# A change to a kernel

A Trainium2 kernel in Tile. Each change is traced through the code before it is run; then its result is given, and at the end why.

## The inputs

The reference program's inputs, by name, type and shape:

~~~text
x: float32 [4, 512, 512]
ctx_512: float32 [4, 512, 128]
g_xattn: float32 [2]
g_ffn: float32 [2]
L0_xattn_Wq: float32 [128, 128]
L0_xattn_Wk: float32 [128, 128]
L0_xattn_gamma_raw: float32 []
L0_ffn_w_gate: float32 [2048, 512]
L0_ffn_w_up: float32 [2048, 512]
L0_ffn_w_down: float32 [512, 2048]
L1_xattn_Wq: float32 [2048, 512]
L1_xattn_w_kc_q: float32 [16, 128, 384]
L1_xattn_w_kc_kv: float32 [16, 128, 128]
L1_xattn_W_qr: float32 [16, 384, 64]
L1_xattn_W_kr: float32 [16, 128, 64]
L1_xattn_Wo: float32 [512, 2048]
L1_ffn_w_norm: float32 [512]
L1_ffn_w_gv: float32 [4096, 512]
L1_ffn_w_out: float32 [512, 2048]
~~~

## The kernel

This version passes the check below.

~~~python
import math
from contextlib import ExitStack
import concourse.bass as bass
import concourse.tile as tile
from concourse import mybir
from concourse.masks import make_identity
from concourse._compat import with_exitstack
F32 = mybir.dt.float32
BF = mybir.dt.bfloat16
AF = mybir.ActivationFunctionType
ALU = mybir.AluOpType
AX = mybir.AxisListType
P = 128
B, S, D = 4, 512, 512
NT = S // P
NC = D // P
FF = 2048
NF = FF // P
DC = 128
NH = 16
DQ = 384
TOPK = max(1, int(S * 0.3))
SIM_SCALE = 1.0 / (math.sqrt(32.0) * 4.0)
EPS = 1e-5
MAGIC = 12582912.0
GONE = -3.0e38
F8 = mybir.dt.float8e4
@with_exitstack
def flamingo_kernel(
    ctx: ExitStack,
    tc: tile.TileContext,
    x, cx, cxT, g_x, g_f, gamma_raw,
    wq0T, wk0T, gateT, upT, downT,
    wqh, wkcq, wkckv, wqr, wkr, woT,
    w_norm, gvT, outT,
    had, cosq, sinq, cosk, sink,
    out,
):
    nc = tc.nc
    const = ctx.enter_context(tc.tile_pool(name="const", bufs=1))
    small = ctx.enter_context(tc.tile_pool(name="small", bufs=4))
    xp = ctx.enter_context(tc.tile_pool(name="xp", bufs=8))
    dram = ctx.enter_context(tc.tile_pool(name="dram", bufs=1, space=bass.MemoryType.DRAM))
    bp = ctx.enter_context(tc.tile_pool(name="bg", bufs=1))
    hp = ctx.enter_context(tc.tile_pool(name="heads", bufs=2))
    wp = ctx.enter_context(tc.tile_pool(name="attn", bufs=2))
    ps = ctx.enter_context(tc.tile_pool(name="ps", bufs=4, space=bass.MemoryType.PSUM))
    pst = ctx.enter_context(tc.tile_pool(name="pst", bufs=2, space=bass.MemoryType.PSUM))
    psb = ctx.enter_context(tc.tile_pool(name="psb", bufs=2, space=bass.MemoryType.PSUM))
    def mm_ps(name):
        return ps.tile([P, 512], F32, tag="mm", name=name)
    def tr_ps(name):
        return pst.tile([P, 4, P], F32, tag="tr", name=name)
    alone = [True]
    turn_of = {"tr": 0, "big": 0, "front": 0}
    def mine(kind, every):
        turn_of[kind] += 1
        return not alone[0] or turn_of[kind] % every == 0
    def bg_ps(name):
        return psb.tile([P, 512], F32, tag="bg", name=name)
    def gate_ps(name):
        return mm_ps(name) if alone[0] else bg_ps(name)
    def bg_tr(name, dt=F32):
        if mine("tr", 4):
            return psb.tile([P, 4, P], dt, tag="bg", name=name)
        return pst.tile([P, 4, P], dt, tag="tr", name=name)
    def two_k(tag, bufs, name):
        return bp.tile([P, 512], F32, tag=tag, name=name, bufs=bufs)
    def front_t(name):
        if mine("front", 2):
            return two_k("front", 3, name)
        return wp.tile([P, 512], F32, tag="pp", name=name, bufs=7)
    def gate_t(name):
        if alone[0]:
            return wp.tile([P, 512], F32, tag="ro", name=name, bufs=7)
        return two_k("gate", 2, name)
    def back_t(name):
        return two_k("back", 2, name)
    def big(name):
        turn_of["big"] += 1
        if not alone[0] or turn_of["big"] % 5 in (1, 3, 0):
            return bp.tile([P, FF], F32, tag="big", name=name, bufs=3)
        t = wp.tile([P, NT, S], F32, tag="pT", name=name)
        return t.rearrange("p j s -> p (j s)")
    ident = const.tile([P, P], F32, tag="ident", name="ident")
    make_identity(nc, ident)
    identb = const.tile([P, P], BF, tag="identb", name="identb")
    nc.vector.tensor_copy(identb, ident)
    ones = const.tile([P, P], F32, tag="ones", name="ones")
    nc.vector.memset(ones, 1.0)
    magic = const.tile([P, 2], F32, tag="magic", name="magic")
    nc.vector.memset(magic[:, 0:1], MAGIC)
    nc.vector.memset(magic[:, 1:2], -MAGIC)
    had_sb = const.tile([P, P], F32, tag="had", name="had_sb")
    nc.scalar.dma_start(had_sb, had)
    wqk = const.tile([P, 2, DC], F32, tag="wqk", name="wqk")
    nc.scalar.dma_start(wqk[:, 0, :], wq0T)
    nc.scalar.dma_start(wqk[:, 1, :], wk0T)
    cos_q = const.tile([P, 3, S], F32, tag="cosq", name="cos_q")
    sin_q = const.tile([P, 3, S], F32, tag="sinq", name="sin_q")
    gx_raw = const.tile([P, 5], F32, tag="graw", name="gx_raw")
    nc.scalar.dma_start(gx_raw[:, 0:2], g_x.partition_broadcast(P))
    nc.scalar.dma_start(gx_raw[:, 2:4], g_f.partition_broadcast(P))
    nc.scalar.dma_start(gx_raw[:, 4:5], gamma_raw.partition_broadcast(P))
    gt = const.tile([P, 4], F32, tag="gt", name="gt")
    nc.scalar.activation(gt, gx_raw[:, 0:4], AF.Tanh)
    tgx0, tgx1, tgf0, tgf1 = (gt[:, i : i + 1] for i in range(4))
    gam = const.tile([P, 1], F32, tag="gam", name="gam")
    nc.scalar.activation(gam, gx_raw[:, 4:5], AF.Sigmoid)
    c_keep = const.tile([P, 1], F32, tag="ck", name="c_keep")
    nc.vector.tensor_scalar(c_keep, gam, -1.0, 1.0, ALU.mult, ALU.add)
    nc.vector.tensor_tensor(c_keep, c_keep, tgx0, ALU.mult)
    c_new = const.tile([P, 1], F32, tag="cn", name="c_new")
    nc.vector.tensor_scalar(c_new, gam, 0.5, tgx0, ALU.mult, ALU.mult)
    def drain(gen):
        try:
            while True:
                next(gen)
        except StopIteration as e:
            return e.value
    def rsqrt_cols(v, n, name):
        w = small.tile([P, n], F32, tag="rs_w", name=f"w_{name}")
        r = small.tile([P, n], F32, tag="rs_r", name=f"r_{name}")
        t = small.tile([P, n], F32, tag="rs_t", name=f"t_{name}")
        nc.vector.tensor_scalar(w, v, EPS, None, ALU.add)
        nc.scalar.activation(t, w, AF.Sqrt)
        nc.vector.reciprocal(r, t)
        nc.vector.tensor_tensor(t, r, r, ALU.mult)
        nc.vector.tensor_tensor(t, t, w, ALU.mult)
        nc.vector.tensor_scalar(t, t, -0.5, 1.5, ALU.mult, ALU.add)
        nc.vector.tensor_tensor(r, r, t, ALU.mult)
        return r
    def ln_stats(tiles, name):
        k = len(tiles)
        st = small.tile([P, k, 6], F32, tag=f"ln_st{k}", name=f"st_{name}")
        mv = small.tile([P, k, 2], F32, tag=f"ln_mv{k}", name=f"mv_{name}")
        for j, t in enumerate(tiles):
            nc.vector.bn_stats(st[:, j, :], t)
            nc.vector.bn_aggr(mv[:, j, :], st[:, j, :])
        return mv, rsqrt_cols(mv[:, :, 1], k, name)
    def ln_tile(dst, src, j, mv, r):
        nc.vector.tensor_scalar(
            dst, src, mv[:, j, 0:1], r[:, j : j + 1], ALU.subtract, ALU.mult
        )
    def scales(amax, mul, name):
        m = small.tile([P, 1], F32, tag="as_m", name=f"m_{name}")
        nc.vector.tensor_scalar(m, amax, mul, EPS, ALU.mult, ALU.max)
        sc = small.tile([P, 1], F32, tag="as_s", name=f"s_{name}")
        nc.vector.reciprocal(sc, m)
        nc.vector.tensor_scalar(sc, sc, 127.0, mul, ALU.mult, ALU.mult)
        return m, sc
    def turned(src, dst, n, name):
        for k in range(n):
            pt = bg_tr(f"ptq_{name}_{k}", BF)
            for c in range(4):
                nc.tensor.transpose(pt[:, c, :], src[:, (4 * k + c) * P : (4 * k + c + 1) * P], identb)
            nc.scalar.copy(dst[:, 4 * k : 4 * k + 4, :], pt)
    def unmagic(dst, src):
        if alone[0]:
            nc.scalar.activation(dst, src, AF.Identity, bias=magic[:, 1:2])
        else:
            nc.vector.tensor_scalar(dst, src, MAGIC, None, ALU.subtract)
    marks = {}
    def ternary(specs, names, hold):
        found = []
        def piece(src, inner, i, name):
            t = big(f"{name}{i}")
            marks["load"] = nc.sync.dma_start(
                t if inner == 1 else t.rearrange("p (c o) -> p c o", c=inner), src(i)
            )
            return t
        for (src, inner, n, dst, count), name in zip(specs, names):
            acc = small.tile([P, n], F32, tag=f"wacc{n}", name=f"acc_{name}")
            held = []
            for i in range(n):
                t = piece(src, inner, i, f"sa_{name}")
                held.append(t)
                junk = bp.tile([P, FF], BF, tag="q", name=f"ja_{name}{i}") if hold else t
                nc.scalar.activation(junk, t, AF.Abs, accum_out=acc[:, i : i + 1])
                yield 4.0
            tot = small.tile([P, 1], F32, tag="wtot", name=f"tot_{name}")
            nc.vector.tensor_reduce(tot, acc, AX.X, ALU.add)
            pt = bg_ps(f"pt_{name}")
            marks["sum"] = nc.tensor.matmul(pt[:, 0:1], ones, tot, start=True, stop=True)
            sc = const.tile([P, 1], F32, tag=f"ws_{name}", name=f"ws_{name}")
            nc.vector.tensor_scalar(sc, pt[:, 0:1], 1.0 / count, EPS, ALU.mult, ALU.max)
            inv = const.tile([P, 1], F32, tag=f"wi_{name}", name=f"wi_{name}")
            nc.vector.reciprocal(inv, sc)
            found.append(sc)
            for i in range(n):
                t = held[i] if hold else piece(src, inner, i, f"sb_{name}")
                nc.scalar.activation(t, t, AF.Identity, scale=inv, bias=magic[:, 0:1])
                marks["sign"] = nc.scalar.activation(
                    dst(i), t, AF.Sign, bias=magic[:, 1:2], saturate=False
                )
                yield 4.0
        return found
    def feed_weights(first, name):
        wa = bp.tile([P, NC, 2 * FF], F8, tag="wa", name=f"wa_{name}")
        wd = bp.tile([P, NF, D], F8, tag="wd", name=f"wd_{name}")
        down = (downT if first else outT).rearrange("(t c p) o -> t p c o", p=P, c=4)
        last = (
            lambda i: down[i], 4, NF // 4,
            lambda i: wd[:, 4 * i : 4 * i + 4, :].rearrange("p c o -> p (c o)"), FF * D,
        )
        if first:
            rows = lambda w: (lambda i: w[i * P : (i + 1) * P, :])
            specs = [
                (rows(gateT), 1, NC, lambda i: wa[:, i, FF:], FF * D),
                (rows(upT), 1, NC, lambda i: wa[:, i, :FF], FF * D),
                last,
            ]
            sg, su, sd = yield from ternary(specs, [f"{name}g", f"{name}u", f"{name}d"], True)
        else:
            part = lambda i: slice((i % 2) * FF, (i % 2 + 1) * FF)
            specs = [
                (
                    lambda i: gvT[(i // 2) * P : (i // 2 + 1) * P, part(i)], 1, 2 * NC,
                    lambda i: wa[:, i // 2, part(i)], 2 * FF * D,
                ),
                last,
            ]
            sg, sd = yield from ternary(specs, [f"{name}v", f"{name}d"], False)
            su = sg
        gd = const.tile([P, 1], F32, tag=f"gd_{name}", name=f"gd_{name}")
        nc.vector.tensor_tensor(gd, sd, tgf0 if first else tgf1, ALU.mult)
        return wa, wd, sg, su, gd
    def woven(*gens):
        live = list(gens)
        while live:
            for gen in list(live):
                try:
                    yield next(gen)
                except StopIteration:
                    live.remove(gen)
    def gated(u, zq, wa, dg, y):
        for o in range(4):
            pg = gate_ps(f"pg_{u}_{o}")
            pu = gate_ps(f"pu_{u}_{o}")
            for pw, at in ((pg, FF + o * 512), (pu, o * 512)):
                for c in range(NC):
                    nc.tensor.matmul(
                        pw, zq[:, c, :], wa[:, c, at : at + 512],
                        start=(c == 0), stop=(c == NC - 1),
                    )
            sg = gate_t(f"sg_{u}_{o}")
            nc.scalar.activation(sg, pg, AF.Silu, scale=dg)
            nc.vector.tensor_tensor(y[:, o * 512 : (o + 1) * 512], sg, pu, ALU.mult)
            yield 0.9
    reached = []
    def tiles(name, ready, wa, back, spread):
        def gate(j):
            zq, dg, du = ready[j]
            y = big(f"ya_{name}_{j}")
            return gated(f"{name}_{j}", zq, wa, dg, y), back(j, y, du)
        def go(gen, parts):
            for _ in range(parts):
                next(gen, None)
        if not alone[0]:
            last = iter(())
            for j in range(NT):
                if j == 2:
                    reached.append(name)
                front, behind = gate(j)
                yield from woven(front, last)
                last = behind
            yield from last
            return
        front, cur = gate(0)
        drain(front)
        last = None
        for j in range(NT):
            front, after = gate(j + 1) if j + 1 < NT else (iter(()), None)
            for k in range(8 if spread else 4):
                if spread:
                    go(cur, 1)
                if k % 2 == 0 or not spread:
                    go(front, 1)
                yield 0.0
            if spread:
                if last:
                    go(last, 4)
                go(cur, 4)
            else:
                go(cur, 4)
            if last:
                drain(last)
            last, cur = cur, after
        drain(last)
        yield 0.0
    def projected(u, z, mul, wd, gd, last):
        parts = 4 if alone[0] and last else 1
        amax = small.tile([P, 1], F32, tag="amax", name=f"amaxh_{u}")
        width = FF // parts
        part = lambda t, k: t[:, k * width : (k + 1) * width]
        if parts > 1:
            am = small.tile([P, parts], F32, tag="amp", name=f"amp_{u}", bufs=1)
            for k in range(parts):
                nc.vector.tensor_reduce(
                    am[:, k : k + 1], part(z, k), AX.X, ALU.max, apply_absolute_value=True
                )
            nc.vector.tensor_reduce(amax, am, AX.X, ALU.max)
        else:
            nc.vector.tensor_reduce(amax, z, AX.X, ALU.max, apply_absolute_value=True)
        yield 2.3
        m, sc = scales(amax, mul, f"h{u}")
        q = bp.tile([P, FF], BF, tag="q", name=f"q_{u}")
        if parts == 1:
            nc.vector.tensor_scalar(z, z, sc, MAGIC, ALU.mult, ALU.add)
            yield 1.9
            unmagic(q, z)
            yield 1.3
        else:
            for k in range(parts):
                nc.vector.tensor_scalar(part(z, k), part(z, k), sc, MAGIC, ALU.mult, ALU.add)
                unmagic(part(q, k), part(z, k))
            yield 1.6
            yield 1.6
        zT = bp.tile([P, NF, P], BF, tag="zT", name=f"zT_{u}")
        turned(q, zT, 4, f"h{u}")
        col = small.tile([P, 1], F32, tag="cols", name=f"col_{u}")
        nc.vector.tensor_scalar(col, m, 1.0 / 127.0, gd, ALU.mult, ALU.mult)
        yield 0.4
        pd = bg_ps(f"pd_{u}")
        for c in range(NF):
            nc.tensor.matmul(
                pd, zT[:, c, :], wd[:, c, :], start=(c == 0), stop=(c == NF - 1)
            )
        return pd, col
    xs = {}
    FILL = 800
    def adjacency(b):
        cT = front_t(f"cT_{b}")
        nc.sync.dma_start(cT, cxT[:, b * S : (b + 1) * S])
        proj = []
        for i in range(2):
            pq = bg_ps(f"pq_{b}_{i}")
            nc.tensor.matmul(pq, wqk[:, i, :], cT, start=True, stop=True)
            t = bp.tile([P, S], F32, tag=f"qk{i}", name=f"qk{i}_{b}")
            nc.scalar.copy(t, pq)
            proj.append(t)
        qT, kT = proj
        if alone[0]:
            adj = hp.tile([P, NT, S], F32, tag="hT", name=f"adj_{b}", bufs=1)
        else:
            adj = big(f"adj_{b}").rearrange("p (j s) -> p j s", j=NT)
        rounds = (TOPK + 7) // 8
        at = (TOPK - 1) % 8
        for two in range(0, NT, 2):
            if two == (0 if alone[0] else NT - 2):
                for k in range(NT):
                    t = xp.tile([P, D], F32, tag="x", name=f"x{b}_{k}")
                    nc.sync.dma_start(t, x[(b * NT + k) * P : (b * NT + k + 1) * P, :])
                    xs[b, k] = t
            pair = range(two, two + 2)
            sims, works, m8 = {}, {}, {}
            for j in pair:
                i = f"{b}_{j}"
                psim = bg_ps(f"psim_{i}")
                nc.tensor.matmul(psim, qT[:, j * P : (j + 1) * P], kT, start=True, stop=True)
                sims[j] = gate_t(f"sim_{i}")
                nc.scalar.activation(sims[j], psim, AF.Copy, scale=SIM_SCALE)
                works[j] = back_t(f"work_{i}")
            cur = dict(sims)
            for r in range(rounds):
                with tc.high_priority(offset=-FILL):
                    for j in pair:
                        m8[j] = small.tile([P, 8], F32, tag="m8", name=f"m8_{b}_{j}_{r}")
                        nc.vector.max(m8[j], cur[j])
                yield 1.3
                with tc.high_priority(offset=-FILL):
                    if r < rounds - 1:
                        for j in pair:
                            nc.vector.match_replace(works[j], m8[j], cur[j], GONE)
                            cur[j] = works[j]
                yield 1.4
            for j in pair:
                sg = front_t(f"sig_{b}_{j}")
                nc.scalar.activation(sg, sims[j], AF.Sigmoid)
                nc.vector.scalar_tensor_tensor(
                    adj[:, j, :], sims[j], m8[j][:, at : at + 1], sg, ALU.is_ge, ALU.mult
                )
        mv, r = ln_stats([xs[b, j] for j in range(NT)], f"a{b}")
        kr = small.tile([P, NT], F32, tag="ckr", name=f"ckr_{b}")
        nc.vector.tensor_scalar(kr, r, c_keep, None, ALU.mult)
        km = small.tile([P, NT], F32, tag="ckm", name=f"ckm_{b}")
        nc.vector.scalar_tensor_tensor(km, mv[:, :, 0], -1.0, kr, ALU.mult, ALU.mult)
        nc.vector.tensor_scalar(kr, kr, 1.0, None, ALU.add)
        yield 5.0
        for j in range(NT):
            i = f"{b}_{j}"
            pt = gate_ps(f"padj_{i}").rearrange("p (k q) -> p k q", k=NT)
            for k in range(NT):
                nc.tensor.transpose(pt[:, k, :], adj[:, k, j * P : (j + 1) * P], ident)
            if alone[0]:
                nc.scalar.activation(
                    xs[b, j], xs[b, j], AF.Identity, bias=km[:, j : j + 1], scale=kr[:, j : j + 1]
                )
            else:
                nc.vector.tensor_scalar(
                    xs[b, j], xs[b, j], kr[:, j : j + 1], km[:, j : j + 1], ALU.mult, ALU.add
                )
            sym = front_t(f"sym_{i}")
            nc.vector.tensor_tensor(sym, adj[:, j, :], pt.rearrange("p k q -> p (k q)"), ALU.add)
            nc.vector.scalar_tensor_tensor(
                xs[b, j], sym, c_new, xs[b, j], ALU.mult, ALU.add
            )
            yield 2.0
    def butterfly(src, dst, pat, parts):
        s4 = src.rearrange(pat, t=2, **parts)
        d4 = dst.rearrange(pat, t=2, **parts)
        return (
            (d4[:, :, 0, :], s4[:, :, 0, :], s4[:, :, 1, :], ALU.add),
            (d4[:, :, 1, :], s4[:, :, 0, :], s4[:, :, 1, :], ALU.subtract),
        )
    def feed0(b, w):
        wa, wd, s_gate, s_up, gd = w
        quick = alone[0]
        if not quick:
            mv, r = ln_stats([xs[b, j] for j in range(NT)], f"f{b}")
            yield 4.5
        ready = []
        for j in range(NT):
            u = f"f{b}_{j}"
            n = front_t(f"n_{u}")
            h = front_t(f"h_{u}")
            if quick:
                mv, r = ln_stats([xs[b, j]], f"f{b}_{j}")
                ln_tile(n, xs[b, j], 0, mv, r)
            else:
                ln_tile(n, xs[b, j], j, mv, r)
            for src, dst, g in ((n, h, 2), (h, n, 1)):
                for args in butterfly(src, dst, "p (g t q) -> p g t q", {"g": g}):
                    (nc.vector if quick else nc.gpsimd).tensor_tensor(*args)
            pt = bg_tr(f"pn_{u}")
            for c in range(NC):
                nc.tensor.transpose(pt[:, c, :], n[:, c * P : (c + 1) * P], ident)
            hT_ = front_t(f"hT_{u}")
            nc.scalar.copy(hT_, pt.rearrange("p c q -> p (c q)"))
            pz = bg_ps(f"pza_{u}")
            for c in range(NC):
                cols = slice(c * P, (c + 1) * P)
                nc.tensor.matmul(pz[:, cols], hT_[:, cols], had_sb, start=True, stop=True)
            amax = small.tile([P, 1], F32, tag="amax", name=f"amaxa_{u}")
            nc.vector.tensor_reduce(amax, pz, AX.X, ALU.max, apply_absolute_value=True)
            yield 1.2
            m, sc = scales(amax, 1.0 / math.sqrt(D), f"a{u}")
            dg = small.tile([P, 1], F32, tag="dg", name=f"dg_{u}", bufs=6)
            nc.vector.tensor_scalar(dg, m, 1.0 / 127.0, s_gate, ALU.mult, ALU.mult)
            du = small.tile([P, 1], F32, tag="du", name=f"du_{u}", bufs=6)
            nc.vector.tensor_scalar(du, m, 1.0 / 127.0, s_up, ALU.mult, ALU.mult)
            nc.vector.tensor_scalar(h, pz, sc, MAGIC, ALU.mult, ALU.add)
            q = bp.tile([P, D], BF, tag="qa", name=f"qa_{u}")
            unmagic(q, h)
            zq = bp.tile([P, NC, P], BF, tag="zq", name=f"zq_{u}", bufs=4)
            turned(q, zq, 1, f"a{u}")
            ready.append((zq, dg, du))
            yield 2.0
        def back(j, ya, du):
            u = f"f{b}_{j}"
            yb = big(f"yb_{u}")
            for src, dst, g in ((ya, yb, 8), (yb, ya, 4), (ya, yb, 2), (yb, ya, 1)):
                for args in butterfly(src, dst, "p (g t q) -> p g t q", {"g": g}):
                    nc.vector.tensor_tensor(*args)
                    yield 1.3
            for k in range(4):
                pt = bg_tr(f"ph_{u}_{k}")
                for c in range(4):
                    at = (4 * k + c) * P
                    nc.tensor.transpose(pt[:, c, :], ya[:, at : at + P], ident)
                hT_ = back_t(f"yT_{u}_{k}")
                nc.scalar.copy(hT_, pt.rearrange("p c q -> p (c q)"))
                pz = bg_ps(f"pzh_{u}_{k}")
                for c in range(4):
                    cols = slice(c * P, (c + 1) * P)
                    nc.tensor.matmul(pz[:, cols], hT_[:, cols], had_sb, start=True, stop=True)
                nc.scalar.activation(
                    yb[:, k * 512 : (k + 1) * 512], pz, AF.Copy, scale=1.0 / math.sqrt(FF)
                )
                yield 0.3
            pd, col = yield from projected(u, yb, du, wd, gd, j == NT - 1)
            nc.vector.scalar_tensor_tensor(xs[b, j], pd, col, xs[b, j], ALU.mult, ALU.add)
            yield 0.8
        yield from tiles(f"f{b}", ready, wa, back, True)
    def feed1(b, w, wn):
        wa, wd, s_gv, _, gd = w
        xr = []
        for j in range(NT):
            if (b, j) in spilled:
                t = xp.tile([P, D], F32, tag="x", name=f"xr{b}_{j}")
                nc.sync.dma_start(t, spilled[b, j])
            else:
                t = xs[b, j]
            xr.append(t)
        mv, r = ln_stats(xr, f"g{b}")
        v = small.tile([P, NT], F32, tag="rms_v", name=f"rv_{b}")
        nc.vector.tensor_tensor(v, r, r, ALU.mult)
        nc.vector.tensor_tensor(v, v, mv[:, :, 1], ALU.mult)
        rr = rsqrt_cols(v, NT, f"rms{b}")
        quick = alone[0]
        if quick:
            cols = small.tile([P, 4, NT], F32, tag="g_cols", name=f"gc_{b}", bufs=1)
            ca, cc, ka, kc = (cols[:, k, :] for k in range(4))
            nc.vector.tensor_tensor(ca, r, rr, ALU.mult)
            nc.vector.scalar_tensor_tensor(cc, mv[:, :, 0], -1.0, ca, ALU.mult, ALU.mult)
        yield 5.5
        ready = []
        for j in range(NT):
            u = f"g{b}_{j}"
            n = front_t(f"n_{u}")
            if quick:
                nc.scalar.activation(
                    n, xr[j], AF.Identity, bias=cc[:, j : j + 1], scale=ca[:, j : j + 1]
                )
                nc.vector.tensor_tensor(n, n, wn, ALU.mult)
            else:
                ln_tile(n, xr[j], j, mv, r)
                nc.vector.scalar_tensor_tensor(xr[j], n, tgf1, xr[j], ALU.mult, ALU.add)
                nc.vector.scalar_tensor_tensor(n, n, rr[:, j : j + 1], wn, ALU.mult, ALU.mult)
            amax = small.tile([P, 1], F32, tag="amax", name=f"amaxg_{u}")
            nc.vector.tensor_reduce(amax, n, AX.X, ALU.max, apply_absolute_value=True)
            yield 2.7
            m, sc = scales(amax, 1.0, f"g{u}")
            du = small.tile([P, 1], F32, tag="du", name=f"du_{u}", bufs=6)
            nc.vector.tensor_scalar(du, m, 1.0 / 127.0, s_gv, ALU.mult, ALU.mult)
            nc.vector.tensor_scalar(n, n, sc, MAGIC, ALU.mult, ALU.add)
            q = bp.tile([P, D], BF, tag="qa", name=f"qa_{u}")
            unmagic(q, n)
            zq = bp.tile([P, NC, P], BF, tag="zq", name=f"zq_{u}", bufs=4)
            turned(q, zq, 1, f"g{u}")
            ready.append((zq, du, du))
            yield 1.8
        if quick:
            nc.vector.tensor_scalar(ka, r, tgf1, None, ALU.mult)
            nc.vector.tensor_tensor(kc, ka, mv[:, :, 0], ALU.mult)
            nc.vector.tensor_scalar(ka, ka, 1.0, None, ALU.add)
        def back(j, y, du):
            u = f"g{b}_{j}"
            if quick:
                nc.vector.tensor_scalar(
                    xr[j], xr[j], ka[:, j : j + 1], kc[:, j : j + 1], ALU.mult, ALU.subtract
                )
            pd, col = yield from projected(u, y, du, wd, gd, j == NT - 1)
            res = back_t(f"res_{u}")
            nc.vector.scalar_tensor_tensor(res, pd, col, xr[j], ALU.mult, ALU.add)
            i = b * NT + j
            nc.sync.dma_start(out[i * P : (i + 1) * P, :], res)
            yield 0.8
        yield from tiles(f"g{b}", ready, wa, back, False)
    NG = NH // 2
    kv, hT = {}, {}
    om_d, kr_d = {}, {}
    spilled = {}
    def ahead():
        cos_k = wp.tile([P, NT, DC], F32, tag="rs", name="cos_k", bufs=3)
        nc.gpsimd.dma_start(cos_k, cosk)
        sin_k = wp.tile([P, NT, DC], F32, tag="rs", name="sin_k", bufs=3)
        nc.gpsimd.dma_start(sin_k, sink)
        kvT = []
        hf = DC // 2
        for b in range(B):
            cb = wp.tile([P, NT, DC], F32, tag="qh", name=f"cb_{b}")
            nc.gpsimd.dma_start(cb, cx[b * S : (b + 1) * S, :].rearrange("(j p) d -> p j d", p=P))
            t = const.tile([P, NT, DC], F32, tag=f"kv{b}", name=f"kv_{b}")
            nc.gpsimd.tensor_tensor(t, cb, cos_k, ALU.mult)
            rt = wp.tile([P, NT, DC], F32, tag="rs", name=f"rt_{b}", bufs=3)
            nc.gpsimd.tensor_tensor(rt[:, :, :hf], cb[:, :, hf:], sin_k[:, :, :hf], ALU.mult)
            nc.gpsimd.tensor_tensor(rt[:, :, hf:], cb[:, :, :hf], sin_k[:, :, hf:], ALU.mult)
            nc.gpsimd.tensor_tensor(t, t, rt, ALU.add)
            kv[b] = t
        yield
        for h in range(NH):
            wv = hp.tile([P, DC], F32, tag="wk", name=f"wv_{h}", bufs=3)
            nc.sync.dma_start(wv, wkckv[h])
            wo = wp.tile([P, D], F32, tag="rs", name=f"wo_{h}", bufs=3)
            nc.sync.dma_start(wo, woT[h])
            po = mm_ps(f"pO_{h}")
            nc.tensor.matmul(po, wv, wo, start=True, stop=True)
            om = wp.tile([P, D], F32, tag="cxo", name=f"oms_{h}", bufs=3)
            nc.scalar.copy(om, po)
            d = dram.tile([P, D], F32, tag=f"om{h}", name=f"omd_{h}")
            nc.gpsimd.dma_start(d, om)
            om_d[h] = d
            yield
        for b in range(B):
            pt = tr_ps(f"pkv_{b}")
            for j in range(NT):
                nc.tensor.transpose(pt[:, j, :], kv[b][:, j, :], ident)
            tT = two_k("gate", 2, f"kvT_{b}") if b < 2 else hp.tile([P, S], F32, tag="om", name=f"kvT_{b}")
            nc.scalar.copy(tT, pt.rearrange("p j q -> p (j q)"))
            kvT.append(tT)
            yield
        for g in range(NG):
            wk = hp.tile([P, P], F32, tag="wk", name=f"wk_{g}", bufs=3)
            nc.sync.dma_start(wk, wkr[g])
            for b in range(B):
                pk = mm_ps(f"pk_{b}_{g}")
                nc.tensor.matmul(pk, wk, kvT[b], start=True, stop=True)
                k = wp.tile([P, S], F32, tag="cxo", name=f"krs_{b}_{g}", bufs=3)
                nc.scalar.copy(k, pk)
                d = dram.tile([P, S], F32, tag=f"kr{b}_{g}", name=f"krd_{b}_{g}")
                nc.gpsimd.dma_start(d, k)
                kr_d[b, g] = d
                yield
    def hidden_T(b):
        mv, r = ln_stats([xs[b, j] for j in range(NT)], f"q{b}")
        t = hp.tile([P, NC, S], F32, tag="hT", name=f"hT_{b}", bufs=1)
        for j in range(NT):
            n = wp.tile([P, D], F32, tag="pp", name=f"nq_{b}_{j}", bufs=7)
            ln_tile(n, xs[b, j], j, mv, r)
            pt = tr_ps(f"phT_{b}_{j}")
            for c in range(NC):
                nc.tensor.transpose(pt[:, c, :], n[:, c * P : (c + 1) * P], ident)
            nc.scalar.copy(t[:, :, j * P : (j + 1) * P], pt)
        hT[b] = t
    def query_weights(b, g):
        u = f"{b}_{g}"
        wqs = []
        for i in range(2):
            wq = hp.tile([P, NC, P], F32, tag="wq", name=f"wq_{u}_{i}")
            nc.sync.dma_start(wq, wqh[2 * g + i])
            wqs.append(wq)
        wc = hp.tile([P, 6 * P], F32, tag="wc", name=f"wc_{u}", bufs=1)
        nc.sync.dma_start(wc, wkcq[g])
        wr = hp.tile([P, 3 * P], F32, tag="wr", name=f"wr_{u}", bufs=1)
        nc.sync.dma_start(wr, wqr[g])
        return wqs, wc, wr
    def out_weights(b, g):
        oms = []
        for h in (2 * g, 2 * g + 1):
            om = hp.tile([P, D], F32, tag="om", name=f"om_{b}_{h}")
            nc.sync.dma_start(om, om_d[h])
            oms.append(om)
        return oms
    def halves(o, lhs, rhs, **flags):
        nc.tensor.matmul(o[64:, :], lhs[1], rhs[1], skip_group_check=True, **flags)
        with tc.high_priority():
            nc.tensor.matmul(o[:64, :], lhs[0], rhs[0], skip_group_check=True, **flags)
    class Pair:
        def __init__(self, b, g):
            self.b, self.g, self.u = b, g, f"{b}_{g}"
            self.qhs, self.ros, self.pps = [], {}, {}
        def head(self, i):
            pq = mm_ps(f"pqh_{self.u}_{i}")
            for c in range(NC):
                nc.tensor.matmul(
                    pq, self.wqs[i][:, c, :], hT[self.b][:, c, :],
                    start=(c == 0), stop=(c == NC - 1),
                )
            qh = wp.tile([P, S], F32, tag="qh", name=f"qh_{self.u}_{i}")
            nc.scalar.copy(qh, pq)
            self.qhs.append(qh)
        def rope(self, i):
            both = []
            for o in range(2):
                pb = mm_ps(f"pb_{self.u}_{i}_{o}")
                at = (2 * i + o) * P
                nc.tensor.matmul(
                    pb, self.wc[:, at : at + P], self.qhs[i if i < 2 else o], start=True, stop=True
                )
                both.append(pb)
            for o in range(2):
                t = o if i < 2 else 2
                ro = wp.tile([P, S], F32, tag="ro", name=f"ro_{self.u}_{i}_{o}", bufs=7)
                rs = wp.tile([P, S], F32, tag="rs", name=f"rs_{self.u}_{i}_{o}", bufs=3)
                nc.vector.tensor_tensor(ro, both[o], cos_q[:, t, :], ALU.mult)
                if i < 2:
                    nc.vector.tensor_tensor(rs, both[1 - o], sin_q[:, t, :], ALU.mult)
                else:
                    for to, fro in ((slice(0, 64), slice(64, P)), (slice(64, P), slice(0, 64))):
                        nc.vector.tensor_tensor(rs[to, :], both[o][fro, :], sin_q[to, t, :], ALU.mult)
                nc.gpsimd.tensor_tensor(ro, ro, rs, ALU.add)
                self.ros[i, o] = ro
        def rotated(self):
            wr, ros, u = self.wr, self.ros, self.u
            self.kr = wp.tile([P, S], F32, tag="kr", name=f"kr_{u}", bufs=1)
            nc.sync.dma_start(self.kr, kr_d[self.b, self.g])
            pr = mm_ps(f"pr_{u}")
            for o in range(3):
                at = 2 * o * 64
                halves(
                    pr, (wr[:, at : at + 64], wr[:, at + 64 : at + P]),
                    (ros[0, o], ros[1, o]) if o < 2 else (ros[2, 0], ros[2, 1]),
                    start=(o == 0), stop=(o == 2),
                )
            self.qr = wp.tile([P, S], F32, tag="qr", name=f"qr_{u}", bufs=1)
            nc.scalar.copy(self.qr, pr)
            self.pT = [
                wp.tile([P, NT, S], F32, tag="pT", name=f"pT_{u}_{i}") for i in range(2)
            ]
        def scores(self, j):
            pss = []
            for i in range(2):
                half = slice(64 * i, 64 * i + 64)
                p = mm_ps(f"pss_{self.u}_{i}_{j}")
                args = (p, self.qr[half, j * P : (j + 1) * P], self.kr[half, :])
                if i == 0:
                    nc.tensor.matmul(*args, start=True, stop=True)
                else:
                    with tc.high_priority():
                        nc.tensor.matmul(*args, start=True, stop=True)
                pss.append(p)
            for i in range(2):
                v = f"{self.u}_{i}_{j}"
                nm = small.tile([P, 1], F32, tag="nm", name=f"nm_{v}")
                nc.vector.tensor_reduce(nm, pss[i], AX.X, ALU.max, negate=True)
                pp = wp.tile([P, S], F32, tag="pp", name=f"pp_{v}", bufs=7)
                sm = small.tile([P, 1], F32, tag="sm", name=f"sm_{v}")
                nc.scalar.activation(pp, pss[i], AF.Exp, bias=nm, accum_out=sm)
                rs = small.tile([P, 1], F32, tag="rsm", name=f"rsm_{v}")
                nc.vector.reciprocal(rs, sm)
                nc.scalar.activation(pp, pp, AF.Copy, scale=rs)
                self.pps[i, j] = pp
        def turn(self, j):
            for i in range(2):
                pt = tr_ps(f"ppt_{self.u}_{i}_{j}")
                pp = self.pps.pop((i, j))
                for l in range(NT):
                    nc.tensor.transpose(pt[:, l, :], pp[:, l * P : (l + 1) * P], ident)
                nc.scalar.copy(self.pT[i][:, :, j * P : (j + 1) * P], pt)
        def attended(self):
            self.cxo = []
            for i in range(2):
                pc = mm_ps(f"pc_{self.u}_{i}")
                for l in range(NT):
                    nc.tensor.matmul(
                        pc, kv[self.b][:, l, :], self.pT[i][:, l, :],
                        start=(l == 0), stop=(l == NT - 1),
                    )
                cxo = wp.tile([P, S], F32, tag="cxo", name=f"cxo_{self.u}_{i}", bufs=3)
                nc.scalar.copy(cxo, pc)
                self.cxo.append(cxo)
        def added(self):
            for j in range(NT):
                po = mm_ps(f"po_{self.u}_{j}")
                for i in range(2):
                    nc.tensor.matmul(
                        po, self.cxo[i][:, j * P : (j + 1) * P], self.oms[i],
                        start=(i == 0), stop=(i == 1),
                    )
                t = xs[self.b, j]
                nc.vector.scalar_tensor_tensor(t, po, tgx1, t, ALU.mult, ALU.add)
    def begin(b, g):
        p = Pair(b, g)
        p.wqs, p.wc, p.wr = query_weights(b, g)
        return p
    def attention(first):
        order = [(b, g) for b in range(B) for g in range(NG)]
        cur = first
        for at, (b, g) in enumerate(order):
            nxt = begin(*order[at + 1]) if at + 1 < len(order) else None
            cur.oms = out_weights(b, g)
            fresh = nxt is not None and nxt.b != b
            for j in range(NT):
                cur.scores(j)
                if nxt:
                    if j == 0:
                        if fresh:
                            hidden_T(nxt.b)
                        nxt.head(0)
                    elif j == 1:
                        nxt.rope(0)
                        nxt.head(1)
                    elif j == 2:
                        nxt.rope(1)
                    else:
                        nxt.rope(2)
                if j > 1:
                    cur.turn(j - 2)
                yield b, g
            cur.turn(NT - 2)
            cur.turn(NT - 1)
            if nxt:
                nxt.rotated()
            cur.attended()
            cur.added()
            if g == NG - 1 and b < B - 1:
                for j in range(NT):
                    d = dram.tile([P, D], F32, tag=f"xd{b}_{j}", name=f"xd_{b}_{j}")
                    nc.sync.dma_start(d, xs[b, j])
                    spilled[b, j] = d
            cur = nxt
    def step(gen, parts):
        for _ in range(parts):
            next(gen, None)
    a0, early, fw = adjacency(0), ahead(), feed_weights(True, "w0")
    step(early, 1)
    w0 = None
    for k in range(NT * ((TOPK + 7) // 8)):
        step(a0, 1)
        if k >= 8 and k % 2 == 0 and w0 is None:
            try:
                next(fw)
            except StopIteration as e:
                w0 = e.value
    w0 = w0 or drain(fw)
    behind = ExitStack()
    for ins in marks.values():
        behind.enter_context(tc.issue_after(ins.ins))
    with behind:
        step(early, 20)
    nc.scalar.dma_start(cos_q, cosq)
    nc.scalar.dma_start(sin_q, sinq)
    with tc.issue_after(marks["load"].ins):
        first = begin(0, 0)
    f0 = feed0(0, w0)
    step(a0, 1)
    for _ in range(NT):
        step(a0, 1)
        step(f0, 2)
    drain(a0)
    for _ in f0:
        step(early, 1)
    drain(early)
    hidden_T(0)
    first.head(0)
    first.head(1)
    for i in range(3):
        first.rope(i)
    first.rotated()
    alone[0] = False
    w1 = []
    def before(b):
        yield from adjacency(b)
        yield from feed0(b, w0)
    def last_weights():
        w1.append((yield from feed_weights(False, "w1")))
        wn = bp.tile([P, D], F32, tag="qk0", name="wn")
        nc.sync.dma_start(wn, w_norm.partition_broadcast(P))
        w1.append(wn)
        for b in range(B - 1):
            yield from feed1(b, *w1)
    total = B * NG * NT
    per = NG * NT
    jobs = [(before(b), 230.0, b * per - NT) for b in range(1, B)]
    jobs.append((last_weights(), 260.0, total))
    job = 0
    done, spent = 0, 0.0
    for _ in attention(first):
        done += 1
        while job < len(jobs):
            gen, cost, until = jobs[job]
            start = jobs[job - 1][2] if job else 0
            want = cost * (done - start) / (until - start)
            ended = False
            while spent < want or done >= until:
                if f"g{B - 2}" in reached:
                    break
                try:
                    spent += next(gen)
                except StopIteration:
                    ended = True
                    break
            if not ended:
                break
            if done < until:
                jobs[job] = (iter(()), 0.0, until)
                break
            job, spent = job + 1, 0.0
    rest = jobs[-1][0]
    while f"g{B - 2}" not in reached:
        next(rest)
    alone[0] = True
    for _ in feed1(B - 1, *w1):
        alone[0] = False
        step(rest, 2)
        alone[0] = True
    drain(rest)
def _hadamard(n):
    import numpy as np
    h = np.ones((1, 1), np.float32)
    while h.shape[0] < n:
        h = np.block([[h, h], [h, -h]])
    return np.ascontiguousarray(h, dtype=np.float32)
def _rope(length, dim):
    import numpy as np
    inv = np.float32(1.0) / np.power(
        np.float32(10000.0), np.arange(0, dim, 2, dtype=np.float32) / np.float32(dim)
    )
    f = np.arange(length, dtype=np.float32)[:, None] * inv.astype(np.float32)[None, :]
    return (
        np.repeat(np.sin(f), 2, axis=-1).astype(np.float32),
        np.repeat(np.cos(f), 2, axis=-1).astype(np.float32),
    )
def _constants():
    import numpy as np
    sin, cos = _rope(S, DQ)
    half = DQ // 2
    sign = np.where(np.arange(DQ) < half, -1.0, 1.0).astype(np.float32)
    sin = sin * sign
    order = np.concatenate(_query_chunks())
    q = lambda t: np.ascontiguousarray(t.T[order].reshape(3, P, S).transpose(1, 0, 2))
    cosq, sinq = q(cos), q(sin)
    sin, cos = _rope(S, DC)
    sin = sin * np.where(np.arange(DC) < DC // 2, -1.0, 1.0).astype(np.float32)
    k = lambda t: np.ascontiguousarray(t.reshape(NT, P, DC).transpose(1, 0, 2))
    return {"had": _hadamard(P), "cosq": cosq, "sinq": sinq, "cosk": k(cos), "sink": k(sin)}
def _query_chunks():
    import numpy as np
    half = DQ // 2
    a, c = np.arange(P), np.arange(P, half)
    return a, a + half, c, c + half
def _pair_columns(w):
    import numpy as np
    a, a1, c, c1 = _query_chunks()
    e, o = w[0::2], w[1::2]
    return np.concatenate(
        [w_[:, :, r] for w_, r in ((e, a), (e, a1), (o, a), (o, a1), (e, c), (e, c1), (o, c), (o, c1))],
        axis=2,
    )
def _pair_rows(w):
    import numpy as np
    a, a1, c, c1 = _query_chunks()
    last = np.concatenate([c, c1])
    return np.concatenate([w_[:, r] for r in (a, a1, last) for w_ in (w[0::2], w[1::2])], axis=2)
_OUT = ((B, S, D), "float32")
def kernel(**inputs):
    import numpy as np
    import concourse.bacc as bacc
    from concourse.bass_utils import run_bass_kernel_spmd as run
    a = {k: np.asarray(v) for k, v in inputs.items()}
    feeds = {
        "x": a["x"].reshape(B * S, D),
        "cx": a["ctx_512"].reshape(B * S, DC),
        "cxT": a["ctx_512"].reshape(B * S, DC).T,
        "g_x": a["g_xattn"],
        "g_f": a["g_ffn"],
        "gamma_raw": a["L0_xattn_gamma_raw"].reshape(1),
        "wq0T": a["L0_xattn_Wq"].T,
        "wk0T": a["L0_xattn_Wk"].T,
        "gateT": a["L0_ffn_w_gate"].T,
        "upT": a["L0_ffn_w_up"].T,
        "downT": a["L0_ffn_w_down"].T,
        "wqh": a["L1_xattn_Wq"].reshape(NH, P, NC, P).transpose(0, 3, 2, 1),
        "wkcq": _pair_columns(a["L1_xattn_w_kc_q"]),
        "wkckv": a["L1_xattn_w_kc_kv"],
        "wqr": _pair_rows(a["L1_xattn_W_qr"]),
        "wkr": a["L1_xattn_W_kr"].reshape(NH // 2, 2, DC, 64).transpose(0, 2, 1, 3).reshape(NH // 2, DC, P),
        "woT": a["L1_xattn_Wo"].T.reshape(NH, P, D),
        "w_norm": a["L1_ffn_w_norm"],
        "gvT": a["L1_ffn_w_gv"].T,
        "outT": a["L1_ffn_w_out"].T,
        **_constants(),
    }
    nc = bacc.Bacc("TRN2", target_bir_lowering=False, num_devices=1)
    arrays, args = {}, {}
    for name, v in feeds.items():
        v = np.ascontiguousarray(v)
        arrays[f"in_{name}"] = v
        args[name] = nc.dram_tensor(
            f"in_{name}", v.shape, mybir.dt.from_np(v.dtype), kind="ExternalInput"
        ).ap()
    args["out"] = nc.dram_tensor(
        "out_0", (B * S, D), F32, kind="ExternalOutput"
    ).ap()
    with tile.TileContext(nc) as tc:
        flamingo_kernel(tc, **args)
    r = run(nc, [arrays], core_ids=[0])
    return r.results[0]["out_0"].reshape(B, S, D)
~~~

## The check

Each version is built for the chip and then run in the instruction-level simulator with its race detector on. The run must end, and the outputs must be finite and agree with the reference within bounds. A version can fail by a data race, a semaphore race, a deadlock, NaN or inf, wrong values, a read of memory that it has not written, or a refusal by the build. The simulator fills memory that was never written with NaN and refuses most reads of bytes that still belong to an earlier tile. Tile gives a tile its slot at its first write; tiles of one tag take their slots in the order in which the code first writes them, while other ready work may be reordered; a deadlock over slots is found when the kernel is built. The race detector takes semaphore waits and drains, with what follows from them, as order. Queue order serves between TensorE's matmuls and transposes, except in the row-tile case below; on another engine it does not order a compute instruction's write after an earlier compute instruction's read, whatever the distance. It also counts as data races, when nothing orders them, two engines on one PSUM bank and 32-partition quadrant, reads included; two matmuls from different row tiles of one tiling mode into one bank and quadrant; and two Pool instructions in which different Q7 cores both read or both write the same 16 partitions, the cores being counted from each operand's start partition. A wait on an engine's compute instruction covers its earlier compute instructions. Most reads of SBUF or PSUM bytes last written under another tensor's name are refused, padding included.

## Change 1, to the kernel above

~~~diff
--- before.py
+++ after.py
@@ -556,7 +556,6 @@
         nc.gpsimd.dma_start(cos_k, cosk)
         sin_k = wp.tile([P, NT, DC], F32, tag="rs", name="sin_k", bufs=3)
         nc.gpsimd.dma_start(sin_k, sink)
-        kvT = []
         hf = DC // 2
         for b in range(B):
             cb = wp.tile([P, NT, DC], F32, tag="qh", name=f"cb_{b}")
@@ -582,26 +581,28 @@
             nc.gpsimd.dma_start(d, om)
             om_d[h] = d
             yield
-        for b in range(B):
-            pt = tr_ps(f"pkv_{b}")
-            for j in range(NT):
-                nc.tensor.transpose(pt[:, j, :], kv[b][:, j, :], ident)
-            tT = two_k("gate", 2, f"kvT_{b}") if b < 2 else hp.tile([P, S], F32, tag="om", name=f"kvT_{b}")
-            nc.scalar.copy(tT, pt.rearrange("p j q -> p (j q)"))
-            kvT.append(tT)
+        yield from keys(0)
+    def keys(b):
+        pt = bg_tr(f"pkv_{b}")
+        for j in range(NT):
+            nc.tensor.transpose(pt[:, j, :], kv[b][:, j, :], ident)
+        kvT = bp.tile([P, FF], BF, tag="q", name=f"kvT_{b}").bitcast(F32)[:, 0:S]
+        nc.scalar.copy(kvT, pt.rearrange("p j q -> p (j q)"))
+        yield
+        for g in range(NG):
+            wk = hp.tile([P, P], F32, tag="wk", name=f"wk_{b}_{g}", bufs=3)
+            nc.sync.dma_start(wk, wkr[g])
+            pk = gate_ps(f"pk_{b}_{g}")
+            nc.tensor.matmul(pk, wk, kvT, start=True, stop=True)
+            if alone[0]:
+                k = wp.tile([P, S], F32, tag="cxo", name=f"krs_{b}_{g}", bufs=3)
+            else:
+                k = front_t(f"krs_{b}_{g}")
+            nc.scalar.copy(k, pk)
+            d = dram.tile([P, S], F32, tag=f"kr{b}_{g}", name=f"krd_{b}_{g}")
+            nc.gpsimd.dma_start(d, k)
+            kr_d[b, g] = d
             yield
-        for g in range(NG):
-            wk = hp.tile([P, P], F32, tag="wk", name=f"wk_{g}", bufs=3)
-            nc.sync.dma_start(wk, wkr[g])
-            for b in range(B):
-                pk = mm_ps(f"pk_{b}_{g}")
-                nc.tensor.matmul(pk, wk, kvT[b], start=True, stop=True)
-                k = wp.tile([P, S], F32, tag="cxo", name=f"krs_{b}_{g}", bufs=3)
-                nc.scalar.copy(k, pk)
-                d = dram.tile([P, S], F32, tag=f"kr{b}_{g}", name=f"krd_{b}_{g}")
-                nc.gpsimd.dma_start(d, k)
-                kr_d[b, g] = d
-                yield
     def hidden_T(b):
         mv, r = ln_stats([xs[b, j] for j in range(NT)], f"q{b}")
         t = hp.tile([P, NC, S], F32, tag="hT", name=f"hT_{b}", bufs=1)
@@ -821,7 +822,12 @@
     alone[0] = False
     w1 = []
     def before(b):
-        yield from adjacency(b)
+        k = keys(b)
+        for n, cost in enumerate(adjacency(b)):
+            yield cost
+            if n % 6 == 6 - 1:
+                step(k, 1)
+        drain(k)
         yield from feed0(b, w0)
     def last_weights():
         w1.append((yield from feed_weights(False, "w1")))
~~~

### Trace

1. Hunks.
- Hunk 1 drops the list `kvT = []` from `ahead`.
- Hunk 2 replaces the two closing loops of `ahead` by `yield from keys(0)`. New `keys(b)` takes PSUM from `bg_tr` and `gate_ps`, kvT from tag "q" (`bp`, one slot), wk from "wk" (3), `k` from "cxo" (3) or "front" (3), and DRAM `kr{b}_{g}`. Tags "gate" and "om" lose their kvT users.
- Hunk 3 makes `before(b)` step `keys(b)` once every sixth yield of `adjacency(b)`, then drain it, then run `feed0`.

2. Shape and operand of kvT. `bp.tile([P, FF], BF, tag="q")` is 2048 x 2 = 4096 bytes; viewed as F32 it is 1024 elements, and `[:, 0:S]` keeps 512, or 2048 bytes. `nc.scalar.copy(kvT, pt.rearrange(...))` writes all 512 columns from a [P, 4, 128] fp32 PSUM tile. `nc.tensor.matmul(pk, wk, kvT, ...)` reads those same 512 columns, fp32 with fp32 `wk`. Only written bytes are read, under one tile. The start is the slot's start, so the element-alignment rule holds. How the builder's `bitcast` is defined on a tile is not printed; tiles already take AP methods such as `rearrange` directly.

3. Is every `kr_d[b, g]` present when read? For b=0, `drain(early)` precedes `first.rotated()`, which reads `kr_d[0, 0]`; `begin(0, 0)` does not touch it. For b=1 the job has until = 32 - 4 = 28. At the 28th yield of `attention`, (0, g=6, j=3), `done >= until` forces the generator to its end. Only afterwards does g=7 call `begin(1, 0)` and later `nxt.rotated()`. For b=3, until is 92, again before the pair g=7 of b=2. `reached` cannot break this early: it gets "g2" only from feed1(2), in the last job. Every key exists, and the DRAM tile carries the write-to-read dependency.

4. Does keys finish inside `before`? Adjacency yields 2 per round, 20 rounds, 2 pairs = 80, then 1, then 4: n runs 0..84. Steps fall at n=5, 11, ..., 83. n=5 does the transposes and kvT; n=11 does g=0; n=35 does g=4; n=53 does g=7; n=59 ends the generator. `drain(k)` then meets StopIteration at once. The pacing is unaffected, since only adjacency's cost is yielded outward.

5. Tag "q" has one slot: can another q tile be first written while kvT still has later readers? Other users are `junk` in `ternary(..., hold)` with hold True and `q` in `projected`.
- Alone: `w0 or drain(fw)` finishes the junk tiles before `step(early, 20)`. One earlier step reached the first yield. The 20 are 16 heads, the kvT yield, and g=0, 1, 2. Five remain.
- Between them, f0's front runs: its quantised tile is tag "qa", not "q".
- Then `for _ in f0: step(early, 1)`: `tiles` with spread yields at k=0..7 of j=0, so g=3, 4, 5, 6, 7 follow k=0..4. At that point `back(0)` has done five butterfly steps of eight. `projected`'s q for tile 0 is met only after the later `go(cur, 4)` calls. So q_f0_0 comes after the last kvT reader.
- In `before(b)`: the previous job's feed0 is complete, kvT is written and read by n=53, and feed0's first q is after the drain. `attention` has no "q". `feed1` runs only in the last job.
The sequence of lifetimes does not interleave.

6. Could q_f0_0 wait for pk_0_7 while pk_0_7 waits for something behind q_f0_0? The pk tiles are tag "mm", and pg/pu of tile 1 for o=0, 1, 2 precede pk_0_7 in that tag. These are released through `y = big(...)`. Up to there f0 needs ya_0, ya_1 and yb_0; three consecutive turns fit in three "big" and two "pT" slots, and the earlier occupants are weight pieces from `ternary`, whose users do not involve q. "ro" has seven slots and `sg` is consumed at once. "cxo" is freed by a DMA to DRAM. No link leads back to q_f0_0.

7. PSUM "bg" (2 slots) outside the alone phase. `bg_tr` always takes "bg" there, and so does `gate_ps`. Code order for b=1: pq0, pq1, psim0, psim1, pkv, pk0..pk4, then psim2, psim3, pk5..pk7, later padj. Suspected cycle: psim2 and psim3 hold both banks until `sims` gets "gate" slots, which need the first pair's `scalar_tensor_tensor`, which needs `sig` from "front". "front" order is cT, krs0..krs4, sig0, sig1, krs5... and krs0..4 need only pk0..pk4, ahead of psim2. So sig0 and sig1 get slots without anything later. krs5..7 then follow pair two's psims. Each wait points backward in code order; the low priority given to the `max` rounds delays work but adds no edge.

8. "wk": wv and wk are both [P, 128] fp32, three slots, each freed by its own matmul. In the alone run the wv tiles all precede wk_0_g. In `before`, wk_b_g is freed by pk_b_g, examined above. No other function uses the tag.

9. The `turn_of["tr"]` counter. keys(0) adds one call, count 1, so pkv_0 takes "tr"; f0's calls move by one, altering which of them take "bg". Each such tile is transposed into and copied out with no yield between, and `pd` is consumed directly after `projected` returns. A two-slot "bg" tolerates either placement. By the final phase keys has added four calls, so the phase modulo 4 is as it was apart from that.

10. `with behind: step(early, 20)`: the edges go from earlier traced marks to the transposes, matmuls, copies and `nc.sync` DMAs of keys(0) traced there. They point forward only. None of the marked instructions reads anything from keys.

11. Races. krs is written by ScalarE and read by a gpsimd-issued DMA; kvT is ACT to PE; Tile semaphores both, and the full DMA increment covers landing. The Trainium skill notes that two engines in one PSUM bank and quadrant collide; each pk/pkv tile occupies a bank of its own, written by PE and then read by ACT under a dependency. No Pool compute is added.

12. Values. `pk = wk.T @ kvT` with wk from `wkr[g]` is unchanged arithmetic, only reordered from g-outer to b-outer. kv[b] is in `const`, complete since the first early step. No tag grows, so space is unchanged.

13. Weighing: no fault was found. The riskiest new access is kvT in the single "q" slot, held across nine steps; the `for _ in f0: step(early, 1)` count and `drain(k)` before `yield from feed0(b, w0)` close it. The residue is the unseen `bitcast` and the shifted slot order. The forecast is a pass.

Verdict before the run: it passes the check (chance of passing: 84 in 100).

### Result

The version passed the check.

## Why change 1 passed

A near version deadlocked:

~~~text
DeadlockException: Deadlock detected!
Tile x2_0_5501 (needed by I-5502, InstDMACopy from kernel.py::353) is waiting for a slot of tag 'x' of pool 'xp' (bufs=8); all of that tag's slots are held by x0_0_163, x0_1_165, x0_2_167, x0_3_169, x1_0_2430, x1_1_2432, x1_2_2434, x1_3_2436.
Tile wk_1_3_2293 (needed by I-2294, InstDMACopy from kernel.py::594) is waiting for a slot of tag 'wk' of pool 'heads' (bufs=3); all of that tag's slots are held by wk_1_0_2015, wk_1_1_2087, wk_1_2_2161.
Tile kvT_1_1954 (needed by I-1955, InstTensorCopy from kernel.py::590) is waiting for a slot of tag 'gate' of pool 'bg' (bufs=2); all of that tag's slots are held by sim_1_0_1923, sim_1_1_1928.
[cut]
~~~

From that version to this one:

~~~diff
--- before.py
+++ after.py
@@ -587,5 +587,5 @@
         for j in range(NT):
             nc.tensor.transpose(pt[:, j, :], kv[b][:, j, :], ident)
-        kvT = two_k("gate", 2, f"kvT_{b}")
+        kvT = bp.tile([P, FF], BF, tag="q", name=f"kvT_{b}").bitcast(F32)[:, 0:S]
         nc.scalar.copy(kvT, pt.rearrange("p j q -> p (j q)"))
         yield
~~~

The place that could most easily have closed a cycle is the storage of kvT inside `before(b)`. For b=1 the first pair's sims fill both "gate" slots. Each sim is read until its `scalar_tensor_tensor`, which needs a sig from "front". Before sig0 the code writes krs0 to krs4 in that same tag: keys steps at n=5, 11, ..., 35, while the pair's sigs come after yield n=39. Every krs needs pk, and pk needs kvT.

In the near version kvT also took "gate", so it waited for the sims, which waited behind krs, which waited for kvT. Its message names this: kvT_1 waits while sim_1_0 and sim_1_1 hold "gate"; wk_1_3 waits behind wk_1_0 to wk_1_2, whose matmuls need kvT. The "front" link is not in the printed part and comes from the code, so it is likely; x2_0 is likely downstream.

`tag="q"` cuts the loop. The last earlier holder is a `q_` tile of the preceding feed0, freed by its transposes; adjacency does not use that tag, and `drain(k)` precedes the next feed0. The rule, that one tag's tiles are first written in code order, comes from the check's text.

On a chip. No chip run of this version is shown, and a pass in the simulator leaves that open.

The trace in hindsight. Step 5 decided it, with the front order in step 7: "q" has no holder that waits on the sims, and krs0 to krs4 precede sig0. Step 7 tested a cycle through psim and "front"; no step followed the one through kvT and "gate" that the near version met.

Two claims are false. The first is in step 5: "`feed1` runs only in the last job". `feed1(B - 1, *w1)` also runs in the closing loop, outside the jobs; it does not change the conclusion, as every kvT is dead by then. The second is in step 6: the users of the weight pieces "do not involve q". With `hold` the `AF.Abs` activation that reads each piece writes `junk`, which takes tag "q". The conclusion stands, as every junk tile comes before kvT_0 in that tag. The other counts recompute: 85 adjacency yields, n=53 for g=7, five keys steps left after `step(early, 20)`, until 28 and 92.

Step 2 left `bitcast` on a tile open; the pass settles that the build takes it and the values agree.

To carry over. When a generator's tiles are interleaved into another's, check each new tile's tag against the tiles the host holds at that point, and follow what those holders need through the code order of every shared tag, here "gate" and "front".
